# A change to a kernel

A Trainium2 kernel in raw Bass. Each change is traced through the code before it is run; then its result is given, and at the end why.

## The inputs

The reference program's inputs, by name, type and shape:

~~~text
L0_attn_hidden_states: float32 [4, 512, 128]
L0_attn_Wq: float32 [128, 128]
L0_attn_bq: float32 [128]
L0_attn_Wk: float32 [128, 128]
L0_attn_bk: float32 [128]
L0_attn_Wv: float32 [128, 128]
L0_attn_bv: float32 [128]
L0_attn_Wo: float32 [128, 128]
L0_attn_bo: float32 [128]
L0_ffn_Ws1: float32 [128, 512]
L0_ffn_bs1: float32 [512]
L0_ffn_Ws2: float32 [256, 128]
L0_ffn_bs2: float32 [128]
L0_ffn_We1: float32 [12, 128, 768]
L0_ffn_be1: float32 [12, 768]
L0_ffn_We2: float32 [12, 384, 128]
L0_ffn_be2: float32 [12, 128]
L0_ffn_Wr: float32 [128, 12]
L0_ffn_br: float32 [12]
L1_attn_W_in: float32 [128, 684]
L1_attn_W_out: float32 [256, 128]
L1_attn_dt_bias: float32 [4]
L1_attn_D_param: float32 [4]
L1_attn_Bn_g: float32 [64]
L1_attn_Bn_b: float32 [64]
L1_attn_Cn_g: float32 [64]
L1_attn_Cn_b: float32 [64]
L1_ffn_router_w: float32 [128, 8]
L1_ffn_w1: float32 [8, 128, 512]
L1_ffn_b1: float32 [8, 512]
L1_ffn_w2: float32 [8, 512, 128]
L1_ffn_b2: float32 [8, 128]
L1_ffn_gamma: float32 [8, 128]
L1_ffn_beta: float32 [8, 128]
~~~

## The kernel

This version passes the check below. Parts that the changes do not touch are left out, as marked.

~~~python
import concourse.bass as bass
from concourse import mybir
from contextlib import ExitStack
import math
FP32 = mybir.dt.float32
BF16 = mybir.dt.bfloat16
FP16 = mybir.dt.float16
I32 = mybir.dt.int32
ALU = mybir.AluOpType
ACT = mybir.ActivationFunctionType
AX = mybir.AxisListType.X
P = 128
D = 128
BATCH, SEQ = 4, 512
TOK = BATCH * SEQ
TILES = TOK // P
TPB = SEQ // P
# ... lines 18 to 23 stand in the diff
MAX_PARTS = 3
ROUND_MAGIC = 12582912.0
class Semaphores:
    def __init__(self, nc):
        self.nc, self.all = nc, []
    def new(self, name):
        self.all.append(self.nc.alloc_semaphore(name=name))
        return self.all[-1]
# ... lines 32 to 34 left out
class Signal:
    def __init__(self, ctx, nc, name):
        self.sem = ctx.new(name)
# ... lines 38 to 42 left out
class Chain:
    def __init__(self, ctx, nc, eng, name):
        self.eng, self.sem, self.n = eng, ctx.new(name), 0
# ... lines 46 to 53 left out
        self.eng.wait_ge(self.sem, self.n)
def bcast_mid(ap, n):
# ... lines 56 to 65 stand in the diff
    bias = bias_signals(nc, ctx, 0)
    w_in, b_in, rows_in = ctx.new("proj_weights_in"), ctx.new("proj_bias_in"), ctx.new("proj_rows_in")
# ... lines 68 to 73 stand in the diff
    def qk(b, i):
        return 2 * b + i + 1
    with nc.Block() as block:
        @block.gpsimd
        def _(pool):
# ... lines 79 to 81 left out
                                       channel_multiplier=mult))
                pool.wait_ge(signal.sem, signal.n)
# ... lines 84 to 90 stand in the diff
            filled(g.memset(m["causal"][:, :, :], 0.0))
            filled(g.memset(m["ones3"][:, :], 1.0))
# ... lines 93 to 95 left out
                          allow_small_or_imprecise_dtypes=True))
            pool.wait_ge(filled.sem, filled.n)
# ... lines 98 to 110 stand in the diff
            pe.wait_ge(w_in, 16 * 6)
            for i in range(4):
                last = nc.tensor.transpose(bank(7)[:, i * D:(i + 1) * D], m["Wraw"][:, i * D:(i + 1) * D], m["ident"][:, :])
            wT_ps(last)
            def x_t(b):
# ... lines 116 to 118 left out
                for c in range(TPB):
                    last = nc.tensor.transpose(bank(b % 2)[:, c * P:(c + 1) * P], m["X"][:, b * TPB + c, :], m["ident"][:, :])
                xT_ps(last)
            x_t(0)
            for b in range(BATCH):
# ... lines 124 to 129 left out
                for i in range(2):
                    if b >= 2:
                        pe.wait_ge(rest.sem, qk(b - 2, i))
# ... lines 133 to 142 left out
        def _(act):
# ... lines 144 to 154 left out
            def heads(b, i):
                act.wait_ge(qk_ps.sem, qk(b, i))
                head(nc.scalar.activation(PARTS[i][:, b, 0, :], bank(QK_BANKS[i][b % 2]), ACT.Identity, bias=m["bqk"][:, i:i + 1]))
            def middles(b, i):
                act.wait_ge(rest.sem, qk(b, i))
                middle(nc.scalar.copy(PARTS[i][:, b, 1, :], m["rest"][:, i, :]))
# ... lines 161 to 169 left out
        @block.vector
        def _(dve):
# ... lines 172 to 177 stand in the diff
            for b in range(BATCH):
                for i in range(2):
                    dve.wait_ge(head.sem, qk(b, i))
                    if b >= 1:
                        dve.wait_ge(low.sem, qk(b - 1, i))
# ... lines 183 to 192 left out
                take(lambda i: m["Vext"][:, 5 * b + 1 + i, :, 0:HD], lambda i: hd(bank(4)[:, i * P:(i + 1) * P]), 3)
                take(lambda i: m["Vext"][0:HALF, 5 * b, :, 0:HD], lambda i: hd(bank(4)[0:HALF, 384:512]), 1)
                take(lambda i: m["Vext"][0:HALF, 5 * b + 4, :, 0:HD], lambda i: hd(bank(5)[0:HALF, 0:P]), 1)
# ... lines 196 to 202 stand in the diff
                for odd in range(2):
                    sp.dma_start(m["Wraw"][HALF * odd:HALF * (odd + 1), i * D:(i + 1) * D],
                                 A["L0_attn_" + w].rearrange("(g o d) n -> o d g n", o=2, d=HD)[odd]).then_inc(w_in, 16)
            sp.dma_start(m["shared_row"][:, :], A["L0_ffn_bs2"].rearrange("(o n) -> o n", o=1).to_broadcast([12, D])).then_inc(bias[0], 16)
            load_biases(sp, m, A["L0_ffn_be1"], A["L0_ffn_be2"], bias[0])
            for i, name in enumerate(("bq", "bk")):
                for odd in range(2):
                    sp.dma_start(m["bqk"][HALF * odd:HALF * (odd + 1), i:i + 1],
                                 A["L0_attn_" + name].rearrange("(g o d x) -> o d g x", o=2, d=HD, x=1)[odd],
# ... lines 212 to 224 stand in the diff
    def row(dst, src):
        load(dst, src.rearrange("(o n) -> o n", o=1).to_broadcast([P, src.shape[0]]))
# ... lines 227 to 231 left out
        load(m["bs1"][:, c:c + 1], A["L0_ffn_bs1"][c * P:(c + 1) * P].rearrange("(p o) -> p o", o=1))
# ... lines 233 to 240 stand in the diff
    for k in range(3):
        if k:
            link(v.tensor_tensor(m["be"][:, :], m["be"][:, :], m["be_parts"][:, k - 1, :], ALU.subtract))
        split(v.tensor_copy(m["be_parts"][:, k, :], m["be"][:, :]))
        dve.wait_ge(split.sem, k + 1)
def load_biases(sp, m, b_up, b_down, loaded):
    sp.dma_start(m["b1rows"][:, :], b_up.rearrange("e (c p) -> (e c) p", p=P)).then_inc(loaded, 16)
    sp.dma_start(m["be"][:, :], b_down).then_inc(loaded, 16)
def place_biases(sp, m, l, loaded, split, moved, zeroed):
    sp.wait_ge(zeroed.sem, 1)
    for k in range(3):
# ... lines 252 to 257 stand in the diff
def replicate(sp, m, b, sem, i, part):
    dst, which = ((m["qrep"], Q_PARTS), (m["krep"], K_PARTS))[i]
    for r in range(len(which)):
        if which[r] == part:
            for odd in range(2):
                p0 = HALF * odd + HD * r
                sp.dma_start(dst[p0:p0 + HD, b % 3, :, :], m["qk_parts"][i][HALF * odd:HALF * (odd + 1), b, part, :]).then_inc(sem, 16)
def replicate_all(sp, m, b, sem):
    for part in range(MAX_PARTS):
        for i in range(2):
            replicate(sp, m, b, sem, i, part)
def stage_attention(nc, m, ctx, A):
    def sg(name):
        return Signal(ctx, nc, "att_" + name)
# ... lines 272 to 278 stand in the diff
    QUADS = HEADS // 4
    WINDOWS = TPB + 1
    MAXES = TPB * QUADS
    PROBS = WINDOWS * QUADS
# ... lines 283 to 288 left out
    number = {u: i for i, u in enumerate(units)}
# ... lines 290 to 292 left out
    def slot(h):
        return 4 * (h // 4) + 2 * (h % 2) + h % 4 // 2
# ... lines 295 to 302 left out
    with nc.Block() as block:
        @block.tensor
        def _(pe):
            def free(unit):
                i = number[unit]
                if i >= 3:
# ... lines 309 to 311 left out
                    else:
# ... lines 313 to 333 stand in the diff
                pe.wait_ge(m_split.sem, n + 1)
                if n >= 1:
                    pe.wait_ge(mT_sb.sem, n)
                if b >= 1 and (b - 1) * TPB + max(0, j - 1) > 0:
                    pe.wait_ge(r_sb.sem, (b - 1) * TPB + max(0, j - 1))
                out = bank(7)[:, 0:HALF].bitcast(BF16)[0:MAX_PARTS * HEADS, :]
                mT_ps(nc.tensor.transpose(out, m["mparts"][:, n % 2, :, :].rearrange("p k h -> p (k h)"), m["identb"][:, :]))
            def scores_t(b, i):
                w, quad = divmod(i, QUADS)
                k0, k1 = max(0, P * w - HALF), min(SEQ, P * w + HALF)
                q0, q1 = max(0, P * (w - 1)), min(SEQ, P * (w + 1))
                c0 = P if w == 0 else 0
                if quad == 0 and w <= TPB - 1:
# ... lines 347 to 349 left out
                for g in range(2):
                    for o in range(2):
                        rows = slice(HALF * o, HALF * o + QK_ROWS + MAX_PARTS)
                        last = nc.tensor.matmul(out[0:k1 - k0, o, g, c0:c0 + q1 - q0],
                                                lhsT=m["krep"][rows, b % 3, 2 * quad + g, k0:k1],
                                                rhs=m["qrep"][rows, b % 3, 2 * quad + g, q0:q1],
                                                start=True, stop=True)
                t_ps(last)
            def values(n, quad):
                b, j = divmod(n, TPB)
                pe.wait_ge(masked.sem, b * PROBS + (j + 1) * QUADS + quad + 1)
                if quad == 0:
                    if n >= 1:
# ... lines 363 to 375 stand in the diff
                if n >= 1:
                    pe.wait_ge(r_sb.sem, n)
# ... lines 378 to 381 left out
                for g in range(4):
                    last = nc.tensor.transpose(bank(7)[:, g * P:(g + 1) * P], m["oT"][:, g * P:(g + 1) * P], m["ident"][:, :])
# ... lines 384 to 390 left out
                cT_ps(nc.tensor.transpose(bank(7)[:, 0:P], m["ctx"][:, n % 2, :], m["ident"][:, :]))
# ... lines 392 to 394 left out
            for i in range(MAXES):
                maxima(0, i)
                if i >= QUADS + 2 and i % QUADS == 2:
                    max_t(0, i // QUADS - 1)
            max_t(0, TPB - 1)
            before = None
            for b in range(BATCH):
                for w in range(WINDOWS):
                    now = chain_of(b, w)
# ... lines 404 to 417 stand in the diff
                            elif quad == 2:
                                values(now, 2)
                                values(now, 3)
                            else:
                                by_query(now)
                    before = now
            context_t(before)
            project(before)
            n = BATCH * TPB - 1
            for quad in range(QUADS):
                values(n, quad)
# ... lines 429 to 432 left out
        def _(dve):
            v = nc.vector
            link = Chain(ctx, nc, dve, "att_chain")
            def reduce(b, i):
                j, q = divmod(i, QUADS)
                c0, c1 = window(j)
# ... lines 439 to 442 left out
            def split(b, j):
                n = b * TPB + j
                dve.wait_ge(s_max.sem, (n + 1) * QUADS)
# ... lines 446 to 458 left out
                ctx_sb(v.tensor_tensor(m["ctx"][:, n % 2, :].rearrange("p (h d) -> p h d", h=HEADS), o[:, :, 0:HD],
                                       bcast_last(m["rden"][:, :], HD), ALU.mult))
            def residual(n):
                dve.wait_ge(w_ps.sem, n + 1)
                r_sb(v.tensor_tensor(m["R"][:, n, :], bank(7)[:, P:2 * P], m["R"][:, n, :], ALU.add))
            def stats(n):
                dve.wait_ge(r_sb.sem, n + 1)
                agg(v.bn_stats(m["bn"][:, n, :], m["R"][:, n, :]))
            def totals(n):
                dve.wait_ge(agg.sem, 2 * n + 1)
                agg(v.bn_aggr(m["mv"][:, n, :], m["bn"][:, n, :]))
            clear(v.memset(bank(6), 0.0))
            for i in range(MAXES):
                reduce(0, i)
                if i % QUADS == QUADS - 1:
                    split(0, i // QUADS)
            xb_sb(v.tensor_tensor(m["R"][:, :, :], m["X"][:, :, :], bcast_mid(m["bo"][:, :], TILES), ALU.add))
            dve.wait_ge(xb_sb.sem, 1)
            before = None
            for b in range(BATCH):
                for w in range(WINDOWS):
                    now = chain_of(b, w)
                    for quad in range(QUADS):
# ... lines 482 to 493 stand in the diff
                        split(b + 1, w)
                    before = now
            for n in (before, BATCH * TPB - 1):
                normalise(n)
                residual(n)
                stats(n)
                totals(n)
            dve.wait_ge(agg.sem, 2 * TILES)
        @block.scalar
        def _(act):
            def exps(b, i):
                w, quad = divmod(i, QUADS)
                keys = HALF if w in (0, 4) else P
                c0, c1 = (P if w == 0 else 0), (P if w == 4 else 2 * P)
                n = b * WINDOWS + w
                if n >= 3 and quad == 0:
                    pb, pw = divmod(n - 3, WINDOWS)
                    act.wait_ge(o_ps.sem, QUADS * (pb * TPB + min(pw + 1, TPB)))
# ... lines 512 to 514 left out
            def max_rows(n):
                act.wait_ge(mT_ps.sem, n + 1)
                b, j = divmod(n, TPB)
                if b >= 2:
                    act.wait_ge(placed[b - 2][j], 16 * 2 * MAX_PARTS)
                mT_sb(nc.scalar.copy(m["m3"][:, b % 2, j * P:(j + 1) * P], bank(7)[:, 0:HALF].bitcast(BF16)[0:MAX_PARTS * HEADS, :]))
# ... lines 521 to 525 left out
            def oT(n):
                act.wait_ge(o_ps.sem, QUADS * (n + 1))
# ... lines 528 to 533 stand in the diff
            for b in range(BATCH):
# ... lines 535 to 549 stand in the diff
        @block.gpsimd
        def _(pool):
            for b in range(BATCH):
                for w in range(WINDOWS):
                    keys = HALF if w in (0, 4) else P
                    n = b * WINDOWS + w
                    for quad in range(QUADS):
                        pool.wait_ge(exped.sem, n * QUADS + quad + 1)
                        t = m["PT"][0:keys, n % 3, 4 * quad:4 * quad + 4, :]
# ... lines 559 to 567 left out
        def _(sp):
# ... lines 569 to 584 left out
            for b in range(1, BATCH):
                sp.wait_ge(m["replicated"][b], REP_INC)
# ... lines 587 to 602 left out
            last = nc.tensor.transpose(m["bank"](banks[q % 2])[:, c * P:(c + 1) * P], m["X"][:, 4 * q + c, :], m["ident"][:, :])
# ... lines 604 to 609 left out
DEPTH = 3
def stage_moe(nc, m, ctx, layer, E, tau, NT, HID, Wr, br, W2):
    def sg(name):
        return Signal(ctx, nc, f"moe{layer}_" + name)
# ... lines 614 to 621 left out
    spread, rooted, inverted, normed, cast = sg("spread"), sg("rooted"), sg("inverted"), sg("normed"), sg("cast")
# ... lines 623 to 631 left out
    loaded = [ctx.new(f"moe{layer}_loaded{i}") for i in range(slots_n)]
# ... lines 633 to 637 left out
    bank = m["bank"]
# ... lines 639 to 656 left out
    with nc.Block() as block:
        @block.tensor
        def _(pe):
# ... lines 660 to 712 left out
            def x_t(t):
                pe.wait_ge(loaded[t % slots_n], 16 * (t // slots_n + 1))
# ... lines 715 to 743 left out
            def spin(count):
                for _ in range(count):
                    nc.tensor.matmul(bank(7), lhsT=m["identb"][:, :], rhs=m["band"][:, :, :].rearrange("p a k -> p (a k)"),
                                     start=True, stop=True)
# ... lines 748 to 754 left out
                    last = nc.tensor.transpose(bank(T_BANKS[q])[:, c * P:(c + 1) * P], m["X"][:, 4 * q + c, :], m["ident"][:, :])
# ... lines 756 to 790 left out
            for t in (NT - 2, NT - 1):
# ... lines 792 to 802 stand in the diff
            if shared:
                for q in range(4):
                    for i, c in enumerate((2, 3, 0, 1)):
                        act.wait_ge(sh_ps.sem, 4 * q + i + 1)
                        dst = (m["sh_gate"] if c >= 2 else m["sh_act"])[:, c % 2, q * 512:(q + 1) * 512]
                        sh_act(nc.scalar.activation(dst, bank(4 + c), ACT.Gelu if c >= 2 else ACT.Identity, bias=m["bs1"][:, c:c + 1]))
# ... lines 809 to 814 stand in the diff
            def x_copy(t):
# ... lines 816 to 819 left out
            def activate(t):
# ... lines 821 to 828 left out
                for c in range(KC):
                    k = UP + first + c
                    gelu(nc.scalar.activation(dst[:, t % DEPTH, c * P:(c + 1) * P], src[:, c * P:(c + 1) * P], ACT.Gelu,
                                              bias=m["W1s"][:, t % DEPTH, k:k + 1]))
# ... lines 833 to 849 left out
        def _(dve):
# ... lines 851 to 853 left out
            spread(v.tensor_scalar(m["std"][:, :], m["mv"][:, :, 1], 1e-5, None, ALU.add))
            less = m["less"][:, 0:E, 0:E]
            link.loose(v.tensor_tensor(less, bcast_mid(m["iota_j"][:, 0:E], E), bcast_last(m["iota_j"][:, 0:E], E), ALU.is_lt))
            dve.wait_ge(rooted.sem, 1)
# ... lines 858 to 860 left out
                normed(v.tensor_scalar(m["X"][:, n, :], m["R"][:, n, :], m["mv"][:, n, 0:1], m["rstd"][:, n:n + 1], ALU.subtract, ALU.mult))
# ... lines 862 to 880 left out
            def product(q):
                dve.wait_ge(sh_act.sem, 4 * (q + 1))
                part = m["sh_act"][:, :, q * 512:(q + 1) * 512]
# ... lines 884 to 886 left out
            cnt, start, part = m["cnt"][:, 0:E], m["start"][:, 0:E], m["part"][:, 0:E, 0:E]
# ... lines 888 to 940 left out
            def residual(t):
                dve.wait_ge(y_ps.sem, t + 1)
                if t >= slots_n:
                    dve.wait_ge(stored[t % slots_n], 16 * (t // slots_n))
                res_sb(v.tensor_tensor(m["y_sb"][:, t % slots_n, 0:D], y_bank(t), m["xin"][:, t % slots_n, :], ALU.add))
# ... lines 946 to 989 left out
        def _(pool):
# ... lines 991 to 997 left out
            for t in range(NT):
                if t >= slots_n:
                    pool.wait_ge(x_used.sem, t - slots_n + 1)
                nc.gpsimd.indirect_dma_start(
                    out=m["xin"][:, t % slots_n, :], out_offset=None, in_=m["x_dram"][layer][:, :],
                    in_offset=bass.IndirectOffsetOnAxis(ap=m["token"][:, t:t + 1], axis=0)).then_inc(loaded[t % slots_n], 16)
            for i in range(slots_n):
                pool.wait_ge(loaded[i], 16 * len(range(i, NT, slots_n)))
        @block.sync
        def _(sp):
            rows = m["x_dram"][layer].rearrange("(c p) d -> p c d", p=P)
            for q in range(4):
                sp.wait_ge(normed.sem, 4 * (q + 1))
                sp.dma_start(rows[:, 4 * q:4 * q + 4, :], m["X"][:, 4 * q:4 * q + 4, :]).then_inc(spilled, 16)
# ... lines 1012 to 1024 left out
def stage_combine(nc, m, ctx, layer, out_dram):
    landed = [ctx.new(f"comb{layer}_landed{i}") for i in range(8)]
    agg, var_in, root, spread, rooted, done = (Signal(ctx, nc, f"comb{layer}_" + x) for x in
# ... lines 1028 to 1033 left out
    with nc.Block() as block:
        @block.gpsimd
        def _(pool):
# ... lines 1037 to 1047 left out
        def _(dve):
# ... lines 1049 to 1053 left out
            def scales(g):
# ... lines 1055 to 1060 left out
                dve.wait_ge(root.sem, g + 1)
                link(v.reciprocal(m["rs"][:, :, a:b], m["rs"][:, :, a:b]))
                link(v.tensor_tensor(m["rs"][:, :, a:b], m["rs"][:, :, a:b], m["w"][:, :, a:b], ALU.mult))
            def tile(n):
                for k in range(2):
                    arrived(n, k)
                    scale = m["w"][:, k, n:n + 1] if layer == 0 else m["rs"][:, k, n:n + 1]
# ... lines 1068 to 1070 left out
            def variance(g):
                a, b = groups[g]
                dve.wait_ge(agg.sem, b)
                spread(v.tensor_scalar(m["std"][:, a:b], m["mv"][:, a:b, 1], 1e-5, None, ALU.add))
            def normalise(g):
                a, b = groups[g]
                dve.wait_ge(rooted.sem, g + 1)
                link(v.reciprocal(m["rstd"][:, a:b], m["root"][:, a:b]))
                for n in range(a, b):
                    done(v.tensor_scalar(m["X"][:, n, :], m["R"][:, n, :], m["mv"][:, n, 0:1], m["rstd"][:, n:n + 1],
                                         ALU.subtract, ALU.mult))
# ... lines 1082 to 1095 left out
        def _(act):
            if layer == 0:
                gexp(nc.scalar.activation(m["gexp"][:, :], m["gap"][:, :], ACT.Exp, scale=1.0 / 1.5))
            for g, (a, b) in enumerate(groups):
# ... lines 1100 to 1102 left out
                act.wait_ge(spread.sem, g + 1)
                rooted(nc.scalar.activation(m["root"][:, a:b], m["std"][:, a:b], ACT.Sqrt))
        if out_dram is not None:
            @block.sync
            def _(sp):
                o = out_dram.rearrange("b (c p) d -> p (b c) d", p=P)
                for a, b in groups:
                    sp.wait_ge(done.sem, b)
                    sp.dma_start(o[:, a:b, :], m["X"][:, a:b, :]).then_inc(stored, 16)
# ... lines 1112 to 1119 left out
def stage_ssm_front(nc, m, ctx, A):
    def sg(name):
        return Signal(ctx, nc, "sf_" + name)
    x_ps, x_sb, a_ps, b_ps, a_sb, b_sb, centred = (sg(x) for x in ("x_ps", "x_sb", "a_ps", "b_ps", "a_sb", "b_sb", "centred"))
    z_ps, z_sb, sq_sb, filled, made = sg("z_ps"), sg("z_sb"), sg("sq_sb"), sg("filled"), sg("made")
# ... lines 1125 to 1130 left out
    bias = bias_signals(nc, ctx, 1)
    bank = m["bank"]
    PJs = m["PJs"]
    with nc.Block() as block:
        @block.sync
        def _(sp):
# ... lines 1137 to 1147 left out
            for dst, src in ((m["Wr1"][:, :], A["L1_ffn_router_w"]),
                             (m["gamma"][:, :], A["L1_ffn_gamma"].rearrange("(o e) d -> o (e d)", o=1).to_broadcast([P, 8 * D])),
                             (m["beta"][:, :], A["L1_ffn_beta"]),
                             (m["W1x"][:, :, 0:512], A["L1_ffn_w1"].rearrange("e p h -> p e h")),
                             (m["w2"][:, :, :], A["L1_ffn_w2"].rearrange("e (c p) d -> p (e c) d", p=P))):
# ... lines 1153 to 1161 stand in the diff
            for n in range(TILES):
                pe.wait_ge(x_sb.sem, n // 4 + 1)
# ... lines 1164 to 1180 left out
            pe.wait_ge(made.sem, made_count)
# ... lines 1182 to 1198 left out
            for i, (lhsT, out) in enumerate((("tri", bank(3)[:, 0:64]), ("tri_strict", bank(3)[:, 64:128]),
                                             ("ones", bank(4)[:, 0:64]), ("tri_low", bank(4)[:, 64:128]))):
# ... lines 1201 to 1220 stand in the diff
            act.wait_ge(s_exp.sem, 1)
# ... lines 1222 to 1231 stand in the diff
            for n in range(TILES // 2):
                x_copy(n)
            act.wait_ge(sh_sb.sem, 1)
            e_sb(s.activation(m["ea"][:, :, :], m["ACn"][:, :, 0:NH], ACT.Exp))
            act.wait_ge(F_sb.sem, 1)
            eF_sb(s.activation(m["FE"][:, 1, :, :], m["FE"][:, 0, :, :], ACT.Exp))
            act.wait_ge(cum_ps.sem, 4)
            for i, dst in enumerate(("eT", "eD")):
                e_sb(s.activation(m[dst][:, :, :], bank(4)[:, i * 64:(i + 1) * 64].rearrange("p (t h) -> p t h", h=NH), ACT.Exp))
            for n in range(TILES // 2, TILES):
                x_copy(n)
            act.wait_ge(filled.sem, fill_count)
            act.wait_ge(angle.sem, 1)
# ... lines 1245 to 1250 stand in the diff
            v = nc.vector
            link = Chain(ctx, nc, dve, "sf_chain")
            dve.wait_ge(win, 16)
            wbc = m["Win"][:, B0:DT0].rearrange("p (k n) -> p k n", k=2)
            link(v.memset(m["dtb"][:, NH:2 * NH], 0.0))
# ... lines 1256 to 1261 stand in the diff
                b_sb(v.tensor_copy(PJs[:, n, :], bank(4 + n % 2)[:, 0:PROJ - B0]))
# ... lines 1263 to 1270 left out
            link(v.tensor_tensor(m["sp"][:, :, :], PJs[:, :, DT0 - B0:TR0 - B0], bcast_mid(m["dtb"][:, :], TILES), ALU.add))
# ... lines 1272 to 1279 left out
            link(v.scalar_tensor_tensor(m["sp"][:, :, :], m["sp"][:, :, :], 0.0, m["sq"][:, :, :], ALU.max, ALU.add))
# ... lines 1281 to 1340 left out
        def _(pool):
# ... lines 1342 to 1350 left out
            for w in range(2):
                for k in range(3):
                    if k or w:
                        pool.wait_ge(made.sem, made.n)
                    select(m["sel"][:, w * TILES:(w + 1) * TILES], [[-1, TILES]], -(3 * w + k) * TILES, 1.0, ALU.not_equal)
            pool.wait_ge(made.sem, made_count)
fill_count, made_count = 5, 9
def stage_ssm_scan(nc, m, ctx):
    def sg(name):
        return Signal(ctx, nc, "ss_" + name)
    t_ps, t_sb, l_ps, e_ps, g_ps, decay, wgt, cts = (sg(x) for x in ("t_ps", "t_sb", "l_ps", "e_ps", "g_ps", "decay", "wgt", "cts"))
    xae, xs, xab, agg = sg("xae"), sg("xs"), sg("xab"), sg("agg")
    st_ps, st_sb, y_ps, yg, o_ps, r_sb = sg("st_ps"), sg("st_sb"), sg("y_ps"), sg("yg"), sg("o_ps"), sg("r_sb")
    bank = m["bank"]
# ... lines 1365 to 1370 left out
    with nc.Block() as block:
        @block.tensor
        def _(pe):
# ... lines 1374 to 1385 left out
                l_ps(nc.tensor.matmul(out, lhsT=m["identb"][:, :], rhs=m["causal"][:, :, :].rearrange("p h t -> p (h t)"),
                                      start=False, stop=True))
# ... lines 1388 to 1402 left out
            def outputs(i):
                n = order[i]
                pe.wait_ge(xs.sem, i + 1)
                if i >= 2:
                    pe.wait_ge(r_sb.sem, i - 1)
# ... lines 1408 to 1425 left out
                        last = nc.tensor.matmul(out[o * HP:(o + 1) * HP, :], lhsT=m["S"][:, b, (c - 1) % 2, h * HP:(h + 1) * HP],
                                                rhs=m["CTs"][:, i % 2, h, :], start=False, stop=True, skip_group_check=True)
# ... lines 1428 to 1445 left out
        def _(dve):
# ... lines 1447 to 1472 left out
                    last = v.scalar_tensor_tensor(dst[:, cols], m["S"][:, b, (c - 1) % 2, cols], m["eT"][0:NS, n, h:h + 1], src[:, cols],
                                                  ALU.mult, ALU.add)
# ... lines 1475 to 1482 left out
            def residual(i):
                n = order[i]
                dve.wait_ge(o_ps.sem, i + 1)
                r_sb(v.tensor_tensor(m["R"][:, n, :], y_bank(i)[:, INNER:INNER + D], m["X"][:, n, :], ALU.add))
            def stats(i):
                dve.wait_ge(r_sb.sem, i + 1)
                agg(v.bn_stats(m["bn"][:, order[i], :], m["R"][:, order[i], :]))
            def totals(i):
                dve.wait_ge(agg.sem, 2 * i + 1)
# ... lines 1492 to 1511 left out
            dve.wait_ge(agg.sem, 2 * TILES)
        @block.gpsimd
        def _(pool):
# ... lines 1515 to 1529 left out
        def _(act):
            for i in range(TILES):
# ... lines 1532 to 1541 left out
                for h in range(NH):
                    decay(nc.scalar.activation(m["Ex"][:, i % 2, h, :], bank(2 + i % 2)[:, h * P:(h + 1) * P], ACT.Exp,
                                               bias=m["nE"][:, n, h:h + 1]))
def build(nc, A, out):
# ... lines 1546 to 1548 left out
    with top:
        made = {}
# ... lines 1551 to 1557 left out
        alloc(top, ident=([P, P], FP32), identb=([P, P], BF16), tri=([P, P], FP32), tri_strict=([P, P], FP32),
              ones=([P, P], FP32), ones3=([P, P], BF16), trib=([P, P], BF16), onesb=([P, P], BF16), band=([P, 2, 256], BF16), causal=([P, 4, P], BF16),
              iota_e=([P, TILES, 12], FP32), iota_j=([P, P], FP32),
              X=([P, TILES, D], FP32), R=([P, TILES, D], FP32),
# ... lines 1562 to 1567 left out
        m["x_dram"] = [nc.dram_tensor(f"token_rows{l}", [TOK, D], FP32, kind="Internal").ap() for l in range(2)]
# ... lines 1569 to 1573 left out
        with layer0:
# ... lines 1575 to 1579 left out
            m["bias3"][0] = layer0.enter_context(nc.sbuf_tensor("bias3_0", [P, 12 * D], BF16))
            with ExitStack() as att:
                alloc(att, WT=([P, 4 * D], FP32), bv=([P, D], FP32), bo=([P, D], FP32), Vext=([P, 20, HEADS, HD + 1], FP32),
                      qrep=([P, 3, 8, SEQ], BF16), krep=([P, 3, 8, SEQ], BF16))
# ... lines 1584 to 1615 left out
            m["bias3"][1] = layer1.enter_context(nc.sbuf_tensor("bias3_1", [P, 8 * D], BF16))
# ... lines 1617 to 1657 left out
~~~

## The check

Each version is built for the chip and then run in the instruction-level simulator with its race detector on. The run must end, and the outputs must be finite and agree with the reference within bounds. A version can fail by a data race, a semaphore race, a deadlock, NaN or inf, wrong values, a read of memory that it has not written, or a refusal by the build. The simulator fills memory that was never written with NaN and refuses most reads of bytes that still belong to an earlier tile. The race detector takes semaphore waits and drains, with what follows from them, as order. Queue order serves between TensorE's matmuls and transposes, except in the row-tile case below; on another engine it does not order a compute instruction's write after an earlier compute instruction's read, whatever the distance. It also counts as data races, when nothing orders them, two engines on one PSUM bank and 32-partition quadrant, reads included; two matmuls from different row tiles of one tiling mode into one bank and quadrant; and two Pool instructions in which different Q7 cores both read or both write the same 16 partitions, the cores being counted from each operand's start partition. A wait on an engine's compute instruction covers its earlier compute instructions. Most reads of SBUF or PSUM bytes last written under another tensor's name are refused, padding included.

## Change 1, to the kernel above

~~~diff
--- before.py
+++ after.py
@@ -18,6 +18,7 @@
 HEADS, HD = 16, 8
 HALF = 64
 MASKED = -1.0e30
+TWO_ONES = 1.0 + 127.0 / 65536.0
 Q_PARTS = [0, 0, 0, 1, 1, 2]
 K_PARTS = [0, 1, 2, 0, 1, 0]
 QK_ROWS = HD * len(Q_PARTS)
@@ -56,10 +57,13 @@
     return ap.unsqueeze(1).to_broadcast([ap.shape[0], n, ap.shape[1]])
 def bcast_last(ap, n):
     return ap.unsqueeze(2).to_broadcast([ap.shape[0], ap.shape[1], n])
+def in_pairs(ap):
+    return ap.rearrange("p g t -> p (g t)").bitcast(FP32)
 def stage_begin(nc, m, ctx, A):
     def sg(name):
         return Signal(ctx, nc, "proj_" + name)
     filled, done, ident_made, krep_ones, vext_ones = sg("filled"), sg("done"), sg("ident_made"), sg("krep_ones"), sg("vext_ones")
+    more_ones, vext_zeros = sg("more_ones"), sg("vext_zeros")
     wT_ps, wT_sb, xT_ps, xT_sb = sg("wT_ps"), sg("wT_sb"), sg("xT_ps"), sg("xT_sb")
     qk_ps, head, rest, middle, low = sg("qk_ps"), sg("head"), sg("rest"), sg("middle"), sg("low")
     v_ps, v_sb = sg("v_ps"), sg("v_sb")
@@ -68,6 +72,7 @@
     x_in = [ctx.new(f"proj_x_in{b}") for b in range(BATCH)]
     m["shared0"] = ctx.new("layer0_shared_loaded")
     m["replicated"] = [ctx.new(f"qk_replicated{b}") for b in range(BATCH)]
+    m["replicated_rest"] = ctx.new("qk_replicated0_rest")
     bank = m["bank"]
     QK_BANKS = ((2, 6), (3, 7))
     PARTS = m["qk_parts"]
@@ -84,7 +89,7 @@
             filled(g.memset(m["ident"][:, :], 0.0))
             pool.wait_ge(filled.sem, 1)
             select(m["ident"][:, :], [[-1, P]], 0, 1, 1.0, ALU.not_equal, ident_made)
-            krep_ones(g.memset(m["krep"][:, 0, :, :], 1.0))
+            krep_ones(g.memset(in_pairs(m["krep"][:, 0, :, :]), TWO_ONES))
             for t, v in ((m["identb"], 0.0), (m["tri"], 1.0), (m["tri_strict"], 1.0), (m["ones"], 1.0)):
                 filled(g.memset(t[:, :], v))
             filled(g.memset(m["band"][:, :, :], 0.0))
@@ -98,13 +103,15 @@
             select(m["identb"][:, :], [[-1, P]], 0, 1, 1.0, ALU.not_equal, done)
             select(m["band"][:, :, :], [[0, 2], [1, 256]], 0, -1, MASKED, ALU.is_ge, done)
             select(m["band"][:, :, :], [[0, 2], [-1, 256]], P, 1, MASKED, ALU.is_ge, done)
-            for third in (1, 2):
-                krep_ones(g.memset(m["krep"][:, third, :, :], 1.0))
             select(m["ones3"][:, :], [[0, P]], 2, -1, 0.0, ALU.is_ge, done)
             select(m["tri"][:, :], [[1, P]], 0, -1, 0.0, ALU.is_ge, done)
             select(m["tri_strict"][:, :], [[1, P]], -1, -1, 0.0, ALU.is_ge, done)
             select(m["causal"][:, :, :], [[0, 4], [1, P]], -1, -1, MASKED, ALU.is_ge, done)
-            pool.wait_ge(krep_ones.sem, 3)
+            pool.wait_ge(krep_ones.sem, 1)
+            for part, made in ((1, middle), (2, low)):
+                for i in range(2):
+                    pool.wait_ge(made.sem, qk(0, i))
+                    replicate(nc.gpsimd, m, 0, m["replicated_rest"], i, part)
         @block.tensor
         def _(pe):
             pe.wait_ge(ident_made.sem, 1)
@@ -172,6 +179,12 @@
             v = nc.vector
             link = Chain(ctx, nc, dve, "proj_chain")
             vext_ones(v.memset(m["Vext"][:, :, :, HD:HD + 1], 1.0))
+            dve.wait_ge(vext_ones.sem, 1)
+            for w in (0, TPB):
+                vext_zeros(v.memset(m["Vext"][HALF:P, w:20:TPB + 1, :, :], 0.0))
+            zero_biases(v, m, 0, *bias)
+            for third in (1, 2):
+                more_ones(v.memset(in_pairs(m["krep"][:, third, :, :]), TWO_ONES))
             split_biases(v, dve, m, 0, link, *bias, m["shared_row"][:, :])
             dve.wait_ge(b_in, 16 * 4)
             dve.wait_ge(rows_in, 16 * 2)
@@ -196,7 +209,8 @@
                 for i in range(2):
                     dve.wait_ge(middle.sem, qk(b, i))
                     low(v.tensor_tensor(PARTS[i][:, b, 2, :], m["rest"][:, i, :], PARTS[i][:, b, 1, :], ALU.subtract))
-            dve.wait_ge(vext_ones.sem, 1)
+            dve.wait_ge(vext_zeros.sem, 2)
+            dve.wait_ge(more_ones.sem, 2)
         @block.sync
         def _(sp):
             for i, w in enumerate(("Wq", "Wk")):
@@ -212,13 +226,13 @@
                                  allow_slow_non_contiguous=True).then_inc(b_in, 16)
             for name in ("bv", "bo"):
                 sp.dma_start(m[name][:, :], A["L0_attn_" + name].rearrange("(o n) -> o n", o=1).to_broadcast([P, D])).then_inc(rows_in, 16)
+            place_biases(sp, m, 0, *bias)
             sp.wait_ge(krep_ones.sem, 1)
-            for part, made in enumerate((head, middle, low)):
-                for i in range(2):
-                    sp.wait_ge(made.sem, qk(0, i))
-                    replicate(sp, m, 0, m["replicated"][0], i, part)
-            place_biases(sp, m, 0, *bias)
+            for i in range(2):
+                sp.wait_ge(head.sem, qk(0, i))
+                replicate(sp, m, 0, m["replicated"][0], i, 0)
             load_shared0(sp, A, m, m["shared0"])
+            biases_placed(sp, *bias)
 def load_shared0(eng, A, m, sem):
     def load(dst, src):
         eng.dma_start(dst, src).then_inc(sem, 16)
@@ -233,8 +247,9 @@
 SHARED0_DMAS = 8
 def bias_signals(nc, ctx, l):
     return ctx.new(f"bias{l}_loaded"), Signal(ctx, nc, f"bias{l}_split"), ctx.new(f"bias{l}_moved"), Signal(ctx, nc, f"bias{l}_zeroed")
+def zero_biases(v, m, l, loaded, split, moved, zeroed):
+    zeroed(v.memset(m["bias3"][l][:, :], 0.0))
 def split_biases(v, dve, m, l, link, loaded, split, moved, zeroed, shared_row=None):
-    zeroed(v.memset(m["bias3"][l][:, :], 0.0))
     dve.wait_ge(loaded, 32 if shared_row is None else 48)
     if shared_row is not None:
         link(v.tensor_tensor(m["be"][:, :], m["be"][:, :], shared_row, ALU.add))
@@ -252,6 +267,7 @@
         sp.wait_ge(split.sem, k + 1)
         sp.dma_start(m["bias3"][l][k:k + 1, :].rearrange("o (e w) -> o e w", e=m["be"].shape[0]),
                      m["be_parts"][:, k, :]).then_inc(moved, 16)
+def biases_placed(sp, loaded, split, moved, zeroed):
     sp.wait_ge(moved, 16 * 3)
 REP_DMAS = 2 * len(Q_PARTS) * 2
 REP_INC = 16 * REP_DMAS
@@ -272,7 +288,7 @@
     s_ps, s_max, m_split, mT_ps, mT_sb = sg("s_ps"), sg("s_max"), sg("m_split"), sg("mT_ps"), sg("mT_sb")
     t_ps, exped, masked, o_ps, oT_sb = sg("t_ps"), sg("exped"), sg("masked"), sg("o_ps"), sg("oT_sb")
     oq_ps, ctx_sb, cT_ps, cT_sb, w_ps = sg("oq_ps"), sg("ctx_sb"), sg("cT_ps"), sg("cT_sb"), sg("w_ps")
-    r_sb, clear, xb_sb, agg = sg("r_sb"), sg("clear"), sg("xb_sb"), sg("agg")
+    r_sb, clear, xb_sb, agg, upper = sg("r_sb"), sg("clear"), sg("xb_sb"), sg("agg"), sg("upper")
     placed = [[ctx.new(f"att_max_placed{b}_{j}") for j in range(TPB)] for b in range(BATCH)]
     weights = ctx.new("layer0_weights_loaded")
     bank = m["bank"]
@@ -313,21 +329,24 @@
                         pe.wait_ge(exped.sem, b * PROBS + k + 1)
             def maxima(b, i):
                 j, q = divmod(i, QUADS)
-                if i == 0:
+                if i == 0 and b == 0:
+                    pe.wait_ge(m["replicated"][0], REP_INC // 2)
+                    pe.wait_ge(m["replicated_rest"], REP_INC // 2)
+                elif i == 0:
                     pe.wait_ge(m["replicated"][b], REP_INC)
                 c0, c1 = window(j)
                 k0 = P * j - HALF
                 free(("max", b, i))
                 out = pair_of_banks(("max", b, i))[:, :, :, c0:c1]
-                for o in range(2):
-                    nc.tensor.matmul(out[:, o], lhsT=m["identb"][:, :], rhs=m["band"][:, :, c0:c1], start=True, stop=False,
-                                     skip_group_check=True)
                 for g in range(2):
                     for o in range(2):
                         rows = slice(HALF * o, HALF * o + QK_ROWS)
-                        last = nc.tensor.matmul(out[:, o, g], lhsT=m["qrep"][rows, b % 3, 2 * q + g, j * P:(j + 1) * P],
-                                                rhs=m["krep"][rows, b % 3, 2 * q + g, k0 + c0:k0 + c1],
-                                                start=False, stop=g == 1, skip_group_check=True)
+                        nc.tensor.matmul(out[:, o, g], lhsT=m["qrep"][rows, b % 3, 2 * q + g, j * P:(j + 1) * P],
+                                         rhs=m["krep"][rows, b % 3, 2 * q + g, k0 + c0:k0 + c1],
+                                         start=g == 0, stop=False, skip_group_check=True)
+                for o in range(2):
+                    last = nc.tensor.matmul(out[:, o], lhsT=m["identb"][:, :], rhs=m["band"][:, :, c0:c1], start=False, stop=True,
+                                            skip_group_check=True)
                 s_ps(last)
             def max_t(b, j):
                 n = b * TPB + j
@@ -363,13 +382,13 @@
                         pe.wait_ge(oT_sb.sem, n)
                     else:
                         pe.wait_ge(clear.sem, 1)
+                        pe.wait_ge(upper.sem, QUADS)
                 for i, w in enumerate((j, j + 1)):
-                    keys = HALF if w in (0, 4) else P
                     c = P * (1 - i)
                     for h in range(4 * quad, 4 * quad + 4):
                         out = bank(6)[32 * (h % 4):32 * (h % 4) + HD + 1, quad * P:(quad + 1) * P]
-                        last = nc.tensor.matmul(out, lhsT=m["Vext"][0:keys, 5 * b + w, h, :],
-                                                rhs=m["PT"][0:keys, (b * WINDOWS + w) % 3, slot(h), c:c + P], start=i == 0, stop=i == 1)
+                        last = nc.tensor.matmul(out, lhsT=m["Vext"][:, 5 * b + w, h, :],
+                                                rhs=m["PT"][:, (b * WINDOWS + w) % 3, slot(h), c:c + P], start=i == 0, stop=i == 1)
                 o_ps(last)
             def by_query(n):
                 pe.wait_ge(oT_sb.sem, n + 1)
@@ -404,14 +423,14 @@
                     for quad in range(QUADS):
                         i = w * QUADS + quad
                         scores_t(b, i)
+                        if quad == 3 and b + 1 < BATCH and w >= 1:
+                            max_t(b + 1, w - 1)
                         if b + 1 < BATCH and i < MAXES:
                             maxima(b + 1, i)
-                        if quad == 0 and before is not None:
+                        if quad == 1 and before is not None:
                             context_t(before)
-                        if quad == 1 and before is not None:
+                        if quad == 2 and before is not None:
                             project(before)
-                        if quad == 2 and b + 1 < BATCH and w >= 1:
-                            max_t(b + 1, w - 1)
                         if now is not None:
                             if quad < 2:
                                 values(now, quad)
@@ -482,12 +501,12 @@
                         i = w * QUADS + quad
                         if quad == 0 and before is not None:
                             normalise(before)
+                        if quad == 2 and before is not None:
+                            residual(before)
+                        if quad == 3 and before is not None:
+                            stats(before)
                         if b + 1 < BATCH and i < MAXES:
                             reduce(b + 1, i)
-                        if quad == 1 and before is not None:
-                            residual(before)
-                        if quad == 2 and before is not None:
-                            stats(before)
                         if quad == 3 and before is not None:
                             totals(before)
                     if b + 1 < BATCH and w < TPB:
@@ -528,6 +547,9 @@
                 if n >= 1:
                     act.wait_ge(oq_ps.sem, n)
                 oT_sb(nc.scalar.copy(m["oT"][:, :], bank(6)))
+            for quad in range(QUADS):
+                upper(nc.scalar.activation(m["PT"][HALF:P, 0, 4 * quad:4 * quad + 4, P:2 * P], m["X"][HALF:P, 4 * quad:4 * quad + 4, :],
+                                           ACT.Copy, scale=0.0))
             for j in range(TPB):
                 max_rows(j)
             before = None
@@ -535,15 +557,15 @@
                 for w in range(WINDOWS):
                     now = chain_of(b, w)
                     for quad in range(QUADS):
+                        if quad == 3 and b + 1 < BATCH and w >= 1:
+                            max_rows((b + 1) * TPB + w - 1)
                         exps(b, w * QUADS + quad)
-                        if quad == 0 and before is not None:
+                        if quad == 1 and before is not None:
                             ctxT(before)
-                        if quad == 2:
-                            if b + 1 < BATCH and w >= 1:
-                                max_rows((b + 1) * TPB + w - 1)
-                            if now is not None:
-                                oT(now)
+                        if quad == 2 and now is not None:
+                            oT(now)
                     before = now
+            nc.scalar.preload_act_table(ACT.Sqrt)
             ctxT(before)
             oT(BATCH * TPB - 1)
             ctxT(BATCH * TPB - 1)
@@ -792,11 +814,13 @@
                 down(t, load_expert(t))
         @block.scalar
         def _(act):
+            act.wait_ge(spread.sem, 1)
+            rooted(nc.scalar.activation(m["root"][:, :], m["std"][:, :], ACT.Sqrt))
             if layer == 0:
                 cast(nc.scalar.copy(m["trib"][:, :], m["tri_strict"][:, :]))
                 cast(nc.scalar.copy(m["onesb"][:, :], m["ones"][:, :]))
-            act.wait_ge(spread.sem, 1)
-            rooted(nc.scalar.activation(m["root"][:, :], m["std"][:, :], ACT.Sqrt))
+            else:
+                nc.scalar.preload_act_table(ACT.Exp)
             for q in range(4):
                 act.wait_ge(xT_ps.sem, q + 1)
                 xT_sb(nc.scalar.copy(m["XT"][:, q * 512:(q + 1) * 512], bank(T_BANKS[q])))
@@ -809,6 +833,7 @@
             else:
                 act.wait_ge(gap.sem, 1)
                 gexp(nc.scalar.activation(m["gexp"][:, :], m["gap"][:, :], ACT.Exp, scale=1.0 / tau))
+                nc.scalar.preload_act_table(ACT.Gelu)
                 for q in range(4):
                     act.wait_ge(wT_ps.sem, q + 1)
                     wT_sb(nc.scalar.copy(m["wT"][:, q * 512:(q + 1) * 512], bank(4 + q)[0:E, :]))
@@ -1153,9 +1178,14 @@
                 sp.dma_start(dst, src).then_inc(m["load1"], 16)
             m["load1_n"] = 16 * 5
             place_biases(sp, m, 1, *bias)
+            biases_placed(sp, *bias)
             sp.wait_ge(rest, 16 * 7)
         @block.tensor
         def _(pe):
+            def spin(count):
+                for _ in range(count):
+                    nc.tensor.matmul(bank(1), lhsT=m["identb"][:, :], rhs=m["band"][:, :, :].rearrange("p a k -> p (a k)"),
+                                     start=True, stop=True)
             transpose_x(nc, pe, m, x_ps, x_sb, (0, 1))
             pe.wait_ge(win, 16)
             pe.wait_ge(centred.sem, 1)
@@ -1201,20 +1231,22 @@
                 cum_ps(nc.tensor.matmul(out.rearrange("p (t h) -> p t h", h=NH), lhsT=m[lhsT][:, :], rhs=adt, start=True, stop=True))
             for n in range(TILES // 2, TILES):
                 x_part(n)
+            spin(8)
             pe.wait_ge(parts.sem, 1)
             for h in range(NH):
                 last = nc.tensor.transpose(bank(5)[:, 0:256].bitcast(BF16)[0:6 * TILES, h * P:(h + 1) * P],
                                            m["FP"][:, h, :, :, :].rearrange("p w k n -> p (w k n)"), m["identb"][:, :])
             pT_ps(last)
+            spin(24)
         @block.scalar
         def _(act):
             s = nc.scalar
             copy_xt(nc, act, m, x_ps, x_sb, (0, 1))
+            s.preload_act_table_set("natural_log_exp_and_others")
             for q in range(4):
                 act.wait_ge(b_sb.sem, 4 * (q + 1))
                 sq_sb(s.activation(m["SQ"][:, 4 * q:4 * q + 4, :, :].rearrange("p t k n -> p t (k n)"), PJs[:, 4 * q:4 * q + 4, 0:2 * NS],
                                    ACT.Square))
-            nc.scalar.preload_act_table_set("natural_log_exp_and_others")
             act.wait_ge(s_in.sem, 1)
             s_exp(s.activation(m["sq"][:, :, :], m["sq"][:, :, :], ACT.Exp, scale=-1.0))
             t_exp(s.activation(m["te"][:, :, :], PJs[:, :, TR0 - B0:AN0 - B0], ACT.Exp, scale=-1.0))
@@ -1222,10 +1254,12 @@
             s_ln(s.activation(m["sq"][:, :, :], m["sq"][:, :, :], ACT.Ln, bias=m["ones"][:, 0:1]))
             act.wait_ge(v_in.sem, 1)
             v_root(s.activation(m["var"][:, :, :], m["var"][:, :, :], ACT.Sqrt))
+            s.preload_act_table(ACT.Silu)
             for j in range(2 * BATCH):
                 b, k = divmod(j, 2)
                 act.wait_ge(z_ps.sem, j + 1)
                 z_sb(s.activation(m["sz"][:, k, b * SEQ:(b + 1) * SEQ], bank(6 + j % 2), ACT.Silu))
+            s.preload_act_table(ACT.Exp)
             def x_copy(n):
                 act.wait_ge(a_ps.sem, n + 1)
                 a_sb(s.copy(m["PJx"][:, n, :], bank(6 + n % 2)[:, 0:INNER]))
@@ -1245,6 +1279,7 @@
             trig(s.activation(m["ang"][:, 0, :], m["ang"][:, 0, :], ACT.Sin))
             trig(s.activation(m["ang"][:, 1, :], m["ang"][:, 1, :], ACT.Sin, bias=m["half_pi"][:, 0:1], scale=-1.0))
             act.wait_ge(pT_ps.sem, 1)
+            s.preload_act_table(ACT.Exp)
             pT_sb(s.copy(m["FT"][:, :, :].rearrange("p h t -> p (h t)"), bank(5)[:, 0:256].bitcast(BF16)[0:6 * TILES, :]))
         @block.vector
         def _(dve):
@@ -1256,6 +1291,7 @@
             link(v.tensor_reduce(m["wmean"][:, :], wbc, AX, ALU.add))
             link(v.tensor_scalar(m["wmean"][:, :], m["wmean"][:, :], 1.0 / NS, None, ALU.mult))
             centred(v.tensor_tensor(wbc, wbc, bcast_last(m["wmean"][:, :], NS), ALU.subtract))
+            zero_biases(v, m, 1, *bias)
             split_biases(v, dve, m, 1, Chain(ctx, nc, dve, "bias1_chain"), *bias)
             for n in range(TILES):
                 dve.wait_ge(b_ps.sem, n + 1)
~~~

### Trace

**Step 1, the hunks.**
- Adds `TWO_ONES` and `in_pairs`: a bf16 view read as FP32.
- New signals `more_ones`, `vext_zeros` and semaphore `replicated_rest`.
- Pool fills `krep` third 0 by pairs. Thirds 1 and 2 move to DVE. Pool issues the part 1 and 2 replicas of batch 0.
- DVE zeroes `Vext[64:128]` for windows 0 and 4; `zero_biases` is split off.
- SP: `place_biases` moves forward, only part 0 is replicated, and `biases_placed` carries the last wait.
- `maxima`: waits split, band matmul moved to the end.
- `values`: 128 rows always, and a new `upper` wait.
- PE, DVE and ACT window orders shift (bank 7).
- ACT writes `PT` upper of slot 0; table preloads are added.
- MoE ACT order changes. SSM front gets `spin` on bank 1, preloads and `zero_biases`.

**Step 2, the pair constant.** bf16 1.0 is 0x3F80, so a pair is 0x3F803F80. Its FP32 mantissa is 0x3F80 = 16256, and 16256/2^23 = 127/65536. The value is exact. The view [128, 8, 512] becomes 4096 bf16, then 2048 fp32, contiguous and 4-byte based.

**Step 3, replica counts.** Part 0 appears 3 times in each list: 3 x 2 halves x 2 operands = 12 DMAs on `replicated[0]`. Parts 1 and 2 give (2+1) x 2 x 2 = 12 on `replicated_rest`. `REP_INC // 2` = 16 x 12 = 192, and both are awaited at `maxima(0, 0)`. Could another waiter still want 384 from `replicated[0]`? The printed SP loop starts at `range(1, BATCH)`; the left-out SP lines cannot be checked. The sources are covered by `made.sem >= qk(0, i)` = 1, 2, and the ones under them by `krep_ones.sem, 1`. The Pool DMA is plain bf16 to bf16, legal on that queue.

**Step 4, fills and SP order in stage_begin.** Do Pool's later selects lose their final wait? `select` ends in `pool.wait_ge(signal.sem, signal.n)`, so each has its own. SP now needs `zeroed` and `split` 1..3 before any `head`. DVE gives `zeroed` before, and `split` 1..3 after, waiting `loaded` 48, which comes from three DMAs SP issued earlier. DVE needs no replica for that, so there is no cycle. The DVE ones for thirds 1 and 2 end at `dve.wait_ge(more_ones.sem, 2)`. `zeroed` still precedes the bias DMAs, and `moved` 48 is waited in both stages.

**Step 5, Vext zeros.** `w:20:5` with w=0 gives 0, 5, 10, 15 and with w=4 gives 4, 9, 14, 19, exactly the half windows. The ones memset touches the same bytes first, and `vext_ones.sem, 1` orders the two. `take` for those windows writes `0:HALF` only, so the upper zeros survive. The end waits for `vext_zeros` 2.

**Step 6, are the new `PT` rows written and finite?** Window 0 reads columns 128:256 (i=0, c=P); window 4 reads 0:128.
- n=0, slot 0: rows 64:128, columns 128:256 come from `upper`, four quads over 16 slots, awaited as `upper.sem, QUADS` at chain 0, quad 0. Its input is loaded `X` times 0.0, shape [64, 4, 128] on both sides.
- n=4, slot 1: last full write is n=1, columns 0:256.
- n=5, slot 2: n=2. n=9, slot 0: n=6. n=10, slot 1: n=7. n=14: n=11. n=15: n=12. n=19: n=16.

All are full windows after masking, and PE passed those `masked` counts in earlier chains. Zero rows in `Vext` then add zero to value and denominator.

**Step 7, the next write of those rows.** `exps` of n=7 waits for n-3=4: pb=0, pw=4, `o_ps` 16, which covers chain 3. n=8 waits for 5: 4 x (4+1) = 20, chain 4. n=3 waits for 4 x 1, chain 0, which also puts it behind ACT's own `upper` write. The ends are ordered.

**Step 8, accumulation in `maxima`.** Each o has its own bank: 2 x 256 fp32 = 2 KiB. `start=g == 0` clears the bank's bits and writes g=0; g=1 finds clear bits and overwrites; the band matmul then finds bits set on all of `c0:c1` in both halves and adds. The PSUM rule in the Trainium skill gives exactly this: one first_mm per bank, later groups on disjoint columns. Row tile 0 writes only the o=0 bank and row tile 64 only the o=1 bank, so two tiles of one mode never share a bank. The identity uses all 128 rows, another mode, as before but after. `s_ps` sits on the last one. Masked sums are -1e30 as before.

**Step 9, bank 7 order.** The final tail leaves `before` = 14, so chain j runs in window j+2, with j=3 in window 0 of the next batch. New PE order: quad 1 `context_t(before)`, quad 2 `project(before)`, quad 3 `max_t`, `maxima`, `by_query(now)`. The relative order is the old one.
- b=0, w=1: `max_t(1, 0)` needs no `r_sb`.
- b=1, w=1: it needs `r_sb` 4; chain 3 is `before`, projected at quad 2, residual at DVE quad 2. It is met.
- b=0, w=3: it needs 1, from residual(0) in that window's quad 2. w=4 needs 2, likewise.

`max_t` therefore cannot meet the residual's bank 7 read. Lines 378 to 381 of `by_query` are left out, but the same number of `max_t` precedes each `by_query`.

**Step 10, can the new order lock?** In window w, PE quad 1 needs max(4w-1) reduced and t(4w) exped: both earlier. ACT quad 1 runs `exps` then `ctxT(before)`, fed by `context_t`. PE quad 2 needs max(4w) reduced and t(4w+1) exped, then `project`. DVE quad 2 blocks in `residual(before)` before `reduce`; PE reaches `project` without reduce(4w+2), since t(4w+2) stands three units after max(4w). PE quad 3 needs max(4w+1). ACT quad 2 runs `oT(now)` after values 2 and 3, and quad 3 `max_rows` before `exps`; `max_t` follows scores 4w+3 and needs none of its exps. `by_query` needs `oT_sb`, already given. `stats` has `r_sb`; `totals` has 2n+1. The last window with b=3 has no maxima and runs through.

**Step 11, later stages.** In MoE ACT, `rooted` needs only `spread`, which DVE gives without `cast`. Table preloads change no data; Copy is in each set. `spin` writes bank 1 with long-lived `identb` and `band`. Its earlier ACT reader is covered by PE's `x_sb` waits up to 4. Other users of bank 1 in the left-out lines 1164 to 1198 cannot be seen; printed ones use banks 3 to 7. The stage end and block barrier stand between `spin(24)` and the scan. That barrier's form is not printed.

**Step 12, weighing.** No printed place leads to a fault. The riskiest new access is the PE read of `PT[64:128]`; `pe.wait_ge(upper.sem, QUADS)` closes it for slot 0, and the earlier full windows with their `masked` waits close the rest. Remaining doubt lies in hidden users of bank 1 and of `replicated[0]`. The forecast is a pass.

Verdict before the run: it passes the check (chance of passing: 84 in 100).

### Result

The version passed the check. It also gave the right result on a Trainium2 chip.

## Why change 1 passed

A near version failed with a data race:

~~~text
RaceCondition: Single-core race (core 0)
WRITE(Vext_1) without proper synchronization with prior op WRITE(Vext_1) which is DVE instruction #1, but this WRITE is only synchronized with DVE instructions through #0.
Prior Instruction I-231 : DVE Memset out=[dt.float32@Vext_1_set+8:[[2880, 128], [9, 320]]] mode=Const constant=1065353216  update:S[proj_vext_ones]++1
Current Instruction I-232 : DVE Memset out=[dt.float32@Vext_1_set+184320:[[2880, 64], [720, 4], [1, 144]]] mode=Const constant=0  update:S[proj_vext_zeros]++1
~~~

From that version to this one (the hunks that bear on the fault; 14 others are left out):

~~~diff
--- before.py
+++ after.py
@@ -179,4 +180,5 @@
             link = Chain(ctx, nc, dve, "proj_chain")
             vext_ones(v.memset(m["Vext"][:, :, :, HD:HD + 1], 1.0))
+            dve.wait_ge(vext_ones.sem, 1)
             for w in (0, TPB):
                 vext_zeros(v.memset(m["Vext"][HALF:P, w:20:TPB + 1, :, :], 0.0))
@@ -208,5 +210,4 @@
                     dve.wait_ge(middle.sem, qk(b, i))
                     low(v.tensor_tensor(PARTS[i][:, b, 2, :], m["rest"][:, i, :], PARTS[i][:, b, 1, :], ALU.subtract))
-            dve.wait_ge(vext_ones.sem, 1)
             dve.wait_ge(vext_zeros.sem, 2)
             dve.wait_ge(more_ones.sem, 2)
~~~

The easiest place to break was the pair of DVE memsets on `Vext`. The first writes 1.0 to column `HD:HD + 1` of all 128 partitions. The next two write 0.0 to every column of partitions 64 to 127 for windows 0 and 4, so column 8 there is written twice. If a one landed last, a padding row would hold 1.0 in the denominator column. The padded rows of `PT` need not be zero, since only `upper` makes them so for the first window.

`dve.wait_ge(vext_ones.sem, 1)` directly after the ones memset orders the writes. The near version had that wait only at the block's end. Its message names I-231, which updates `proj_vext_ones`, and I-232, which starts at 184320 = 64 x 2880 with pattern `[720, 4]`, the windows 0, 5, 10, 15. It says I-232 is synchronized only through DVE instruction #0. The rule comes from the message: nearness on the DVE queue is not order for two overlapping writes. In the kernel before the change the end wait was enough, because `take` writes only columns `0:HD`, apart from the ones.

The trace in hindsight. The forecast was right. Step 5 decided it: it lists windows 0, 5, 10, 15 and 4, 9, 14, 19 and closes the double write with `vext_ones.sem, 1`. 

Steps 9 and 10 lean on `chain_of` and on the order of `units`, and step 8 on `pair_of_banks`, none of them printed. Step 11 left open who else uses bank 1 and the form of the block barrier; step 3 left open another waiter on `replicated[0]`. The pass in the simulator shows that none of these breaks the check, and the chip run gave the right result.

To carry over. When a change adds a memset over bytes that an earlier memset on the same VectorE queue also writes, look for a semaphore wait between the two, not only one at the end of the block.
